# A change to a kernel

A Trainium2 kernel in raw Bass. Each change is traced through the code before it is run; then its result is given, and at the end why.

## The inputs

From the reference program:

~~~python
kernel_name = 'mk_decoder_preln_d1_seqx_r4_0ad0e3'
~~~

The reference program's inputs, by name, type and shape:

~~~text
x: float32 [8, 512, 256]
ctx_512: float32 [8, 512, 128]
L0_attn_W_qkv: float32 [768, 256]
L0_attn_b_qkv: float32 [768]
L0_attn_W_out: float32 [256, 256]
L0_attn_b_out: float32 [256]
L0_xattn_Wk: float32 [256, 256]
L0_xattn_bk: float32 [256]
L0_xattn_Wq: float32 [256, 256]
L0_xattn_bq: float32 [256]
L0_xattn_Wv: float32 [256, 256]
L0_xattn_bv: float32 [256]
L0_xattn_Wck: float32 [128, 256]
L0_xattn_bck: float32 [256]
L0_xattn_Wcq: float32 [256, 256]
L0_xattn_bcq: float32 [256]
L0_xattn_Wcv: float32 [128, 256]
L0_xattn_bcv: float32 [256]
L0_xattn_Wp: float32 [256, 256]
L0_xattn_bp: float32 [256]
L0_ffn_Wg: float32 [256, 16]
L0_ffn_w1: float32 [16, 256, 1024]
L0_ffn_w2: float32 [16, 1024, 256]
~~~

## The kernel

This version passes the check below. Parts that the changes do not touch are left out, as marked.

~~~python
from contextlib import ExitStack
import numpy as np
import concourse.bass as bass
from concourse import mybir
F32 = mybir.dt.float32
F16 = mybir.dt.float16
BF16 = mybir.dt.bfloat16
U32 = mybir.dt.uint32
ALU = mybir.AluOpType
ACT = mybir.ActivationFunctionType
AX_X = mybir.AxisListType.X
P = 128
NB, T, D, DC = 8, 512, 256, 128
H, HD = 16, 16
TT = T // P
FT = D // P
GH = 4
NG = H // GH
# ... lines 19 to 25 stand in the diff
STACK = 3 * HD
MROWS = STACK + 2
PAIRS = H // 2
S_BANKS = ((1, 2), (0, 1), (2, 0)) * 10 + ((1, 2), (1, 0))
WSCALE = 16.0
# ... lines 31 to 40 stand in the diff
def q_from(kind, kt):
    return kt * P if kind == "B" else 0
class Body:
    def __init__(self, kind, prev, nxt, nx2, n, dn=0, route=False):
# ... lines 45 to 60 stand in the diff
        return self.base[sem] + self.i * self.stride.get(sem, 0) + k if self.stride.get(sem, 0) \
            else self.base[sem] + k
    def batch(self, ahead=0):
        n = self.n + ahead
        if n < NB:
            return n + self.dn * self.i if self.dn else n
        b = (n - NB) // 2
        return b + (self.dn // 2) * self.i if self.dn else b
    def counts(self):
        c, run, prep, had = {}, self.kind is not None, self.nxt, self.prev is not None
        c["scores_q"] = c["max_done"] = (2 * (SLOTS - LEAD) if run else 0) + (2 * LEAD if prep else 0)
# ... lines 72 to 75 left out
        c["scores_k"] = c["exp_done"] = 2 * SLOTS if run else 0
# ... lines 77 to 80 left out
        c["recip_done"] = c["attn_mul"] = int(had)
        c["attn_hi"] = c["attn_out"] = FT if self.n == 24 else int(self.fin is not None)
        c["recip_stored"] = 16 * int(had)
# ... lines 84 to 95 stand in the diff
        for s in ("rope_in", "rope_cos", "rope_sin", "rope_out"):
            c[s] = rope
        c["swap_in_0"] = c["swap_in_1"] = 16 * rope if self.n >= 0 else 0
        for j in range(4):
            c[f"first_swap_{j}"] = 32 if self.n < 0 else 0
        c["hi_out"] = c["lo_out"] = 4 if self.nx2 else 0
        c["parts_stored"] = 128 if self.nx2 else 0
        c["stack_in"] = 16 * len(LOADS) if prep else 0
        c["v_out"] = 4 if prep else 0
        c["x_out"] = 2 if self.fin else 0
# ... lines 106 to 108 left out
        c["scattered"] = c["back_scattered"] = 16 * TT * rt
# ... lines 110 to 112 left out
    def av(self, t):
        kind = self.kind if t >= 3 else self.prev
        if not kind:
            return None
        half = (t + 1) % 2
        unit = (t - 3 - half) % SLOTS
        first = q_from(kind, unit % 8 // 2)
        q0, q1 = max(first, half * T // 2), (half + 1) * T // 2
        return (t < 3, unit, q0, q1, q0 == first) if q0 < q1 else None
    def av_count(self, t):
        return sum(self.av(i) is not None for i in range(t + 1))
# ... lines 124 to 143 stand in the diff
            return ("jobs_done" if self.n == -2 else "rope_in" if self.n < 0 else "negmax_rows" if self.kind else "route_dve"), 0
        _, name, j = self.jobs()[idx]
        if name == "proj" and self.n < 0:
            return "rope_in", 1
        if name == "proj":
            return ("rope_in" if self.nx2 == "A" else "lo_out"), j + 1
        if name == "negmax":
            return "negmax_rows", (j if j else 4) if self.kind else 1
        return {"xT": ("xT_lo", j + 1), "ctxT": ("ctxT_lo", 1), "zT": ("zT_out", j + 1), "v": ("v_out", 2 * j + 2),
                "out": ("x_out", j + 1), "logits": ("route_dve", 2),
                "count": ("route_dve", 12)}[name]
ROUTE_STEPS = 18
LOADS = [(qk, hh, rows, kept) for qk, halves in ((0, ((0, 0, 1), (1, 0, 2))), (1, ((0, 0, 2), (2, 1, 1))))
         for rows, kept in ((half[0], half[1:]) for half in halves) for hh in range(2)]
def plan():
    blocks = [
        (1, [Body(None, None, None, "A", -2)]),
        (1, [Body(None, None, "A", "A", -1)]),
        (1, [Body("A", None, "A", "A", 0)]),
        (1, [Body("A", "A", "A", "A", n) for n in range(1, 6)]),
# ... lines 164 to 173 left out
    for (_, (first,)), (_, (second,)) in (blocks[0:2],):
        first.ahead = second
# ... lines 176 to 197 left out
def need(eng, sem, value):
    if not isinstance(value, int) or value > 0:
        eng.wait_ge(sem, value)
def build(nc, a):
    blocks, total = plan()
    ctx = ExitStack()
    with ctx:
        def sb(name, shape, dt):
            return ctx.enter_context(nc.sbuf_tensor(name, shape, dt))
        def sem(name):
            return ctx.enter_context(nc.semaphore(name))
# ... lines 209 to 213 left out
        psK = ctx.enter_context(nc.psum_tensor("psK", [P, RING_K, T], F32))
        psO = ctx.enter_context(nc.psum_tensor("psO", [P, T], F32))
        psM = ctx.enter_context(nc.psum_tensor("psM", [P, T], F32))
        X = sb("X", [P, NB, TT * D], F32)
# ... lines 218 to 222 left out
        xn = sb("xn", [P, TT, D], F32)
        xT = sb("xT", [P, 2, FT, T], F16)
# ... lines 225 to 245 left out
        ctxT = shared[:, 1536:2048].bitcast(F16).rearrange("p (a t) -> p a t", a=2)
        zT = shared[:, 2048:3072].rearrange("p (f t) -> p f t", f=FT)
# ... lines 248 to 259 left out
        negmax = sb("negmax", [P, 2, S_UNITS // NG], F32)
        mrows = sb("mrows", [TT * GH, 2, P], F16)
        stats = sb("stats", [P, TT, 6], F32)
        lnt = sb("lnt", [P, 7, TT], F32)
        rstd = sb("rstd", [P, TT], F32)
# ... lines 265 to 301 left out
        later_x = [sem(f"x{n}_in") for n in range(2, NB)]
# ... lines 303 to 321 left out
        def product(out, left, right, ks):
            steps = [(k, x, y) for k in ks for x, y in products]
# ... lines 324 to 357 left out
        def _(sp):
# ... lines 359 to 363 left out
            for j, src in enumerate((a["L0_attn_b_out"], a["L0_xattn_bp"])):
                sp.dma_start(bias_o[:, j, :], src.rearrange("(o n) -> o n", o=1).to_broadcast([P, D])).then_inc(bias_in, 16)
            for j, src in enumerate((a["L0_attn_b_qkv"][2 * D:3 * D], a["L0_xattn_bv"], a["L0_xattn_bcv"])):
                sp.dma_start(bias_v[:, j, :], src.rearrange("(o n) -> o n", o=1).to_broadcast([P, D])).then_inc(bias_in, 16)
            def load_x(n):
                sp.dma_start(X[:, n, :].rearrange("p (t d) -> p t d", t=TT),
                             a["x"][n].rearrange("(t p) d -> p t d", p=P)).then_inc(later_x[n - 2], 16)
# ... lines 371 to 383 left out
            for b in stretches(sp, blocks):
                np_ = 1 - b.parity
                jobs = b.jobs()
                for t in range(SLOTS):
# ... lines 388 to 399 left out
                    if b.route and t == 14:
                        need(sp, s["x_out"], b.at("x_out", 2 if b.fin else 0))
                        gb = b.batch(-1) if b.kind is None else b.batch(-2)
                        sp.dma_start(a["out"][bass.ds(gb, 1)].rearrange("o (t p) d -> p (o t) d", p=P),
                                     X[:, bass.ds(gb, 1), :].rearrange("p o (t d) -> p (o t) d", t=TT)).then_inc(s["x_stored"], 16)
# ... lines 405 to 436 left out
                    if t == b.recip_slot and b.prev:
# ... lines 438 to 444 left out
                    if b.nxt and t in b.load_slots:
# ... lines 446 to 448 left out
                        for i in [i for i, slot in enumerate(b.load_slots) if slot == t]:
# ... lines 450 to 453 left out
                                         ).then_inc(s["stack_in"], 16)
                    for slot, name, j in jobs:
# ... lines 456 to 462 stand in the diff
                                             parts[:, qk, ft, half, :]).then_inc(s["parts_stored"], 16)
                    if 0 <= b.n <= 5 and t in FILL_SLOTS and 6 * b.n + FILL_SLOTS.index(t) < 33:
# ... lines 465 to 476 left out
            sp.wait_ge(s["scattered"], total["scattered"])
            def load_rows(e, c):
                sp.dma_start(rows_sb[c], rows_dram[bass.ds(e * CAP, CAP), :].rearrange("(s p) m -> p s m", p=P)
# ... lines 480 to 482 left out
            with sp.Fori(0, E // 2 - 1) as i:
                for c in range(2):
# ... lines 485 to 490 left out
                    sp.dma_start(w2_sb[c], a["L0_ffn_w2"][bass.ds(i * 2 + 2 + c, 1)].rearrange("o (k p) m -> p (o k) m", p=P)
# ... lines 492 to 496 left out
        def _(pe):
            def keep_warm(out, n):
                for _ in range(n):
                    nc.tensor.matmul(out, wo1[:, 0, 0, 0:P], wo1[:, 0, :, :], start=True, stop=True, skip_group_check=True)
            def keep_last(b, name, j):
                if (name, j) == ("out", 0):
                    pe.wait_ge(s["max_done"], total["max_done"])
                    for done, k, n in (("recip_done", 1, 6), ("recip_stored", 16, 12), ("recip_in", 16 * FT, 5), ("attn_mul", 1, 4),
                                       ("attn_sum", 1, 2)):
                        pe.wait_ge(s[done], b.at(done, k))
                        keep_warm(psS[:, 0, :], n)
                if (name, j) == ("zT", 0):
# ... lines 509 to 517 stand in the diff
                if b.n == -1:
                    pe.wait_ge(cst_set, 15)
                    pe.wait_ge(s["rope_in"], b.at("rope_in"))
# ... lines 521 to 525 left out
                for t in range(SLOTS):
                    av = b.av(t)
                    if av:
# ... lines 529 to 531 left out
                        if first:
                            need(pe, s["exp_done"], b.at("exp_done", 0 if prev else 2 * unit + 4))
                            if not prev and unit == 0:
                                pe.wait_ge(s["v_out"], b.at("v_out"))
                            if kt == 0:
                                need(pe, s["av_out"], b.at("av_out", int(b.prev is not None) + g))
# ... lines 538 to 542 left out
                    def maxima():
# ... lines 544 to 555 left out
                        banks = S_BANKS[u // 2]
                        for hh in range(2):
                            rows = slice(PART * hh, PART * hh + STACK)
                            mm = nc.tensor.matmul(psS[:, banks[hh], 0:n], stack_of(par, 0)[rows, hp, qt * P:(qt + 1) * P],
                                                  stack_of(par, 1)[rows, hp, 0:n], start=True, stop=kind != "B",
                                                  skip_group_check=kind == "B")
                            if kind != "B":
                                mm.then_inc(s["scores_q"], 1)
                        if kind == "B":
                            for hh in range(2):
                                rows = slice(PART * hh, PART * (hh + 1))
                                nc.tensor.matmul(psS[:, banks[hh], n - P:n], unit_a[rows, :], mask_q[rows, :], start=False,
                                                 stop=False, skip_group_check=True)
                            for hh in range(2):
                                rows = slice(PART * hh, PART * (hh + 1))
                                mm = nc.tensor.matmul(psS[:, banks[hh], n - PART:n], unit_b[rows, :], mask_q[rows, 0:PART],
                                                      start=False, stop=True, skip_group_check=True)
                                mm.then_inc(s["scores_q"], 1)
                    def exponents():
                        if not b.kind:
                            return
# ... lines 577 to 583 stand in the diff
                        hp = 2 * g + t % 2
                        for hh in range(2):
                            rows = slice(PART * hh, PART * hh + MROWS)
                            mm = nc.tensor.matmul(psK[:, banks[hh], q0:T], stack_of(b.parity, 1)[rows, hp, kt * P:(kt + 1) * P],
                                                  stack_of(b.parity, 0)[rows, hp, q0:T],
                                                  start=True, stop=b.kind != "B", skip_group_check=b.kind == "B")
                            if b.kind != "B":
                                mm.then_inc(s["scores_k"], 1)
                        if b.kind == "B":
                            for hh in range(2):
                                rows = slice(PART * hh, PART * (hh + 1))
                                nc.tensor.matmul(psK[:, banks[hh], q0:q0 + PART], unit_a[rows, :], mask_k[rows, PART:P], start=False,
                                                 stop=False, skip_group_check=True)
                            for hh in range(2):
                                rows = slice(PART * hh, PART * (hh + 1))
                                mm = nc.tensor.matmul(psK[:, banks[hh], q0:q0 + P], unit_b[rows, :], mask_k[rows, :], start=False,
                                                      stop=True, skip_group_check=True)
# ... lines 601 to 608 stand in the diff
                        if b.n == 24:
                            keep_last(b, name, j)
                        freed = b.freed(idx - 1)
                        if not (b.n < 0 and name == "proj" and j) and (b.n != 24 or (name, j) not in (("out", 1), ("zT", 1))):
                            need(pe, s[freed[0]], b.at(*freed))
# ... lines 614 to 621 stand in the diff
                            pe.wait_ge(s["ctx_in"], b.at("ctx_in", 16))
                            for tt in range(TT):
                                mm = nc.tensor.transpose(psM[:, tt * P:(tt + 1) * P], ctx_sb[:, tt, :], ident)
                        elif name == "proj":
                            ft, qk = j // 2, j % 2
                            if j == 0 and b.nx2 != "C":
                                pe.wait_ge(s["xT_lo"], b.at("xT_lo", 2))
                                if b.n < 0:
                                    pe.wait_ge(w_lo, 1)
                            if b.nx2 == "C" and qk == 1:
                                pe.wait_ge(s["ctxT_lo"], b.at("ctxT_lo", 1))
                                mm = product(psM[:, :], lambda x, k: wc[:, 0, x, ft * P:(ft + 1) * P],
                                             lambda y, k: ctxT[:, y, :], range(1))
                            else:
                                def w(x, k):
                                    if b.nx2 == "A":
                                        return wqkv[:, x, k, qk * D + ft * P:qk * D + (ft + 1) * P]
                                    return wx[:, 3 if b.nx2 == "C" else qk, x, k, ft * P:(ft + 1) * P]
                                mm = product(bank, w, lambda y, k: xT[:, y, k, :], range(FT))
                        elif name == "v":
                            for i in range(2):
                                tt = 2 * j + i
                                out = psM[:, i * D:(i + 1) * D]
                                if b.nxt == "C":
                                    mm = product(out, lambda x, k: ctxT[:, x, tt * P:(tt + 1) * P], lambda y, k: wc[:, 1, y, :],
                                                 range(1))
                                    continue
                                mm = product(out, lambda x, k: xT[:, x, k, tt * P:(tt + 1) * P],
                                             lambda y, k: wqkv[:, y, k, 2 * D:3 * D] if b.nxt == "A" else wx[:, 2, y, k, :],
                                             range(FT))
                        elif name == "negmax":
                            k = j if b.kind and j else (4 if b.kind else 1)
                            g = j if b.kind else 0
                            pe.wait_ge(s["max_done"], b.at("max_done", 2 * (8 * ((j or 4) - 1) + 4) if b.kind else 16))
                            mm = nc.tensor.transpose(psM[0:TT * GH, 0:P], negmax[:, g % 2, :], ident)
                        elif name == "out":
                            pe.wait_ge(s["attn_out"], b.at("attn_out", FT if b.n == 24 else 1))
                            w = wo1 if b.fin == "A" else wp
                            for i in range(2):
                                tt = 2 * j + i
                                mm = product(bank[:, i * D:(i + 1) * D], lambda x, k: attn[:, x, k, tt * P:(tt + 1) * P],
                                             lambda y, k: w[:, y, k, :], range(FT))
                        elif name == "logits":
                            pe.wait_ge(s["zT_out"], b.at("zT_out", 2))
                            pe.wait_ge(w_in, 16 * 9)
                            for tt in range(TT):
                                for k in range(FT):
                                    mm = nc.tensor.matmul(psM[:, tt * E:(tt + 1) * E], zT[:, k, tt * P:(tt + 1) * P],
                                                          wg[:, k, :], start=k == 0, stop=k == FT - 1)
                        elif name == "count":
                            pe.wait_ge(s["onehot_out"], b.at("onehot_out", 1))
                            for tt in range(TT + 1):
                                for o in range(min(tt + 1, TT)):
                                    w = tri if o == tt else ones_bf[:, :]
# ... lines 676 to 683 stand in the diff
                        pe.wait_ge(s["scattered"], total["scattered"])
                        keep_warm(psS[:, 0, :], 8)
            pe.wait_ge(s["route_dve"], total["route_dve"])
# ... lines 687 to 733 left out
        def _(act):
# ... lines 735 to 743 left out
            for b in stretches(act, blocks):
# ... lines 745 to 748 left out
                for t in range(SLOTS):
# ... lines 750 to 759 left out
                    elif b.fin and t == b.attn_slot:
                        act.wait_ge(*((s["attn_mul"], b.at("attn_mul", 1)) if b.fin == "A" else
# ... lines 762 to 782 left out
                    if b.kind:
# ... lines 784 to 786 left out
                        for i in range(2):
                            act.wait_ge(s["scores_k"], b.at("scores_k", 2 * t + i + 1))
                            nc.scalar.activation(probs[:, t % P_RING, i, q0:T], psK[:, S_BANKS[t][i], q0:T], ACT.Exp,
                                                 scale=SM_SCALE / (1 if b.kind == "A" else WSCALE ** 2)
                                                 ).then_inc(s["exp_done"], 1)
                    for idx, (slot, name, j) in enumerate(jobs):
                        if slot == t and name in ("xT", "zT", "ctxT", "proj", "negmax"):
                            act.wait_ge(s["jobs_done"], b.at("jobs_done", idx + 1))
                            if name == "xT":
                                need(act, s["v_out"], b.at("v_out"))
                                nc.scalar.copy(xT[:, 0, j, :], psM[:, :]).then_inc(s["xT_out"], 1)
                            elif name == "zT":
                                nc.scalar.copy(zT[:, j, :], job_bank(b, name, j)).then_inc(s["zT_out"], 1)
                            elif name == "ctxT":
                                nc.scalar.copy(ctxT[:, 0, :], psM[:, :]).then_inc(s["ctxT_out"], 1)
# ... lines 802 to 818 left out
                        if name == "proj" and b.nx2 == "A" and t == slot + (5 if b.n < 0 else 7):
                            act.wait_ge(s["rope_out"], b.at("rope_out", j + 1))
# ... lines 821 to 836 left out
            def step(e, c, loaded, ahead=True):
# ... lines 838 to 849 left out
            step(1, 1, 32)
            with act.Fori(0, E // 2 - 2) as i:
                step(i * 2 + 2, 0, i * 16 + 32)
                step(i * 2 + 3, 1, i * 16 + 48)
            step(E - 2, 0, 16 * (E // 2))
            step(E - 1, 1, 0, ahead=False)
        @block.vector
        def _(dve):
# ... lines 858 to 860 left out
            def expert_lo(e, c, which):
                src, dst, hi, out = ((w1_sb[c], w1_parts[c], w1_hi, w1_lo), (w2_sb[c], w2_parts[c], w2_hi, w2_lo))[which]
                dve.wait_ge(hi, e + 1)
                nc.vector.scalar_tensor_tensor(out=dst[:, 1, :, :], in0=src, scalar=WSCALE, in1=dst[:, 0, :, :],
                                               op0=ALU.mult, op1=ALU.subtract).then_inc(out, 1)
            def split_low(high, low, k):
# ... lines 867 to 878 stand in the diff
                    nc.vector.tensor_tensor(lnt[:, 1, :], mean_e, mean_o, ALU.subtract)
                    nc.vector.tensor_tensor(lnt[:, 2, :], ss_e, ss_o, ALU.add).then_inc(s["ln_step"], 1)
                    dve.wait_ge(s["ln_step"], b.at("ln_step", 3 * k - 2))
                    nc.vector.tensor_tensor(lnt[:, 3, :], lnt[:, 1, :], lnt[:, 1, :], ALU.mult).then_inc(s["ln_step"], 1)
                    nc.vector.tensor_scalar(lnt[:, 5, :], lnt[:, 0, :], 0.5, None, ALU.mult)
                    dve.wait_ge(s["ln_step"], b.at("ln_step", 3 * k - 1))
                    nc.vector.scalar_tensor_tensor(out=lnt[:, 4, :], in0=lnt[:, 3, :], scalar=D / 4.0, in1=lnt[:, 2, :],
                                                   op0=ALU.mult, op1=ALU.add).then_inc(s["ln_step"], 1)
# ... lines 887 to 907 stand in the diff
                    for j in range(2):
                        later, u, k = s_unit(b, t, j)
                        kind = has_s(b, later)
# ... lines 911 to 914 left out
                        n = (u % 8 // 2 + 1) * P if kind == "B" else T
# ... lines 916 to 918 left out
                        nc.vector.tensor_reduce(negmax[:, g % 2, at:at + 1], psS[:, S_BANKS[u // 2][j], 0:n], AX_X, ALU.max,
                                                negate=True).then_inc(s["max_done"], 1)
                    if t == b.recip_slot and b.prev:
# ... lines 922 to 925 left out
                    if b.n == 24 and t == 5:
# ... lines 927 to 929 left out
                        for ft in range(FT):
                            o = nc.vector.tensor_tensor(recipB[:, ft, :], packed[:, ft, :], recipB[:, ft, :], ALU.mult)
# ... lines 932 to 936 left out
                        for ft in range(FT):
                            dve.wait_ge(s["attn_hi"], b.at("attn_hi", ft + 1))
                            nc.vector.tensor_tensor(attn[:, 1, ft, :], recipB[:, ft, :], attn[:, 0, ft, :], ALU.subtract
# ... lines 940 to 942 left out
                    if ln and t in b.ln_steps and b.n != -1:
                        if b.nx2 == "A" and t == b.ln_steps[0]:
                            if b.n < 0:
# ... lines 946 to 958 stand in the diff
                        lo, hi = slice(0, PART), slice(PART, P)
                        neg = consts[:, P:2 * P]
                        nc.vector.tensor_copy(unit_a[lo, :], ident[lo, :]).then_inc(cst_set, 1)
# ... lines 962 to 973 left out
                    if b.n == -1 and t == 17:
                        nc.vector.tensor_scalar(bias_qk[:, 2:6, :], bias_qk[:, 2:6, :], WSCALE, None, ALU.mult)
# ... lines 976 to 984 left out
                    for slot, name, j in jobs:
                        if name == "proj" and b.n == -2 and t == slot + 2:
# ... lines 987 to 990 left out
                            nc.vector.tensor_tensor(rs_, rs_, rope_cs[:, 1, :], ALU.mult).then_inc(s["rope_sin"], 1)
                            dve.wait_ge(s["rope_cos"], b.at("rope_cos", j + 1))
                            dve.wait_ge(s["rope_sin"], b.at("rope_sin", j + 1))
                            nc.vector.tensor_tensor(rs_, rs_, rc, ALU.add).then_inc(s["rope_out"], 1)
                        if name == "proj" and b.n == -2 and t == slot + 5:
                            dve.wait_ge(s["hi_out"], b.at("hi_out", j + 1))
# ... lines 997 to 1003 stand in the diff
                        if name == "proj" and b.nx2 != "A":
                            ft, qk = j // 2, j % 2
                            dve.wait_ge(s["hi_out"], b.at("hi_out", j + 1))
                            nc.vector.scalar_tensor_tensor(
                                out=parts[:, qk, ft, 1, :], in0=psM[:, :],
                                scalar=bias_qk[:, 2 * "ABC".index(b.nx2) + qk, ft:ft + 1], in1=parts[:, qk, ft, 0, :],
                                op0=ALU.add, op1=ALU.subtract).then_inc(s["lo_out"], 1)
                        elif name == "negmax":
                            k = j if b.kind and j else (4 if b.kind else 1)
                            dve.wait_ge(s["negmax_hi"], b.at("negmax_hi", k))
                            nc.vector.scalar_tensor_tensor(out=mrows[:, 1, :], in0=psM[0:TT * GH, 0:P], scalar=1.0 / MSCALE,
                                                           in1=mrows[:, 0, :], op0=ALU.mult, op1=ALU.subtract
                                                           ).then_inc(s["negmax_rows"], 1)
                        elif name == "xT":
                            dve.wait_ge(s["xT_out"], b.at("xT_out", j + 1))
                            nc.vector.tensor_tensor(xT[:, 1, j, :], psM[:, :], xT[:, 0, j, :], ALU.subtract).then_inc(s["xT_lo"], 1)
                        elif name == "ctxT":
                            dve.wait_ge(s["ctxT_out"], b.at("ctxT_out", 1))
                            nc.vector.tensor_tensor(ctxT[:, 1, :], psM[:, :], ctxT[:, 0, :], ALU.subtract).then_inc(s["ctxT_lo"], 1)
                        elif name == "v":
                            dve.wait_ge(s["jobs_done"], done)
                            for i in range(2):
                                tt = 2 * j + i
                                nc.vector.scalar_tensor_tensor(
                                    out=V[:, np_, tt, :].rearrange("p (h c) -> p h c", h=PAIRS)[:, :, HD:3 * HD],
                                    in0=psM[:, i * D:(i + 1) * D].rearrange("p (h c) -> p h c", h=PAIRS), scalar=1.0 / WSCALE,
                                    in1=bias_v[:, "ABC".index(b.nxt), :].rearrange("p (h c) -> p h c", h=PAIRS),
                                    op0=ALU.mult, op1=ALU.add).then_inc(s["v_out"], 1)
                        elif name == "out":
                            dve.wait_ge(s["jobs_done"], done)
                            need(dve, s["x_bias"], b.at("x_bias", 0))
                            xs = X[:, bass.ds(b.batch(-1), 1), 2 * j * D:2 * (j + 1) * D].rearrange("p o d -> p (o d)")
                            nc.vector.scalar_tensor_tensor(out=xs, in0=job_bank(b, name, j), scalar=1.0 / WSCALE, in1=xs,
# ... lines 1037 to 1046 stand in the diff
                        def wide(j):
                            return rt[:, j, :].rearrange("p (t e) -> p t e", e=E)
                        def over(j):
                            return rs[:, j, :, None].to_broadcast([P, TT, E])
                        gb = b.batch(-1) if b.kind is None else b.batch(-2)
                        idx = [i for i, job in enumerate(jobs) if job[1] == "logits"][0]
                        if t == b.chain_slots[0]:
                            dve.wait_ge(s["jobs_done"], b.at("jobs_done", idx + 1))
                            logits = psM[:, 0:TT * E].rearrange("p (t e) -> p t e", e=E)
                            chain(nc.vector.tensor_reduce(rs[:, 0, :], logits, AX_X, ALU.max), 1)
                            chain(nc.vector.tensor_tensor(wide(0), logits, over(0), ALU.subtract), 2)
                        if t == b.chain_slots[1]:
# ... lines 1059 to 1061 left out
                            chain(nc.vector.tensor_tensor(wide(2), wide(1), over(2), ALU.mult), 5)
                            chain(nc.vector.tensor_reduce(rs[:, 3, :], wide(2), AX_X, ALU.max), 6)
                        if t == b.chain_slots[2]:
# ... lines 1065 to 1089 left out
            def rows_low(e, c):
                dve.wait_ge(rows_hi, e + 1)
                nc.vector.tensor_tensor(rowsT[c][:, 1, :, :], psR[c].rearrange("p (m s) -> p m s", m=FT), rowsT[c][:, 0, :, :],
                                        ALU.subtract).then_inc(rows_lo, 1)
            def relu_low(e, c, split=False):
                for f2 in range(FF // 2):
# ... lines 1096 to 1098 left out
                    nc.vector.scalar_tensor_tensor(out=hT[c][:, 1, 2 * f2:2 * f2 + 2, :], in0=psH[f2].rearrange("p (f s) -> p f s", f=2),
                                                   scalar=0.0, in1=hT[c][:, 0, 2 * f2:2 * f2 + 2, :],
                                                   op0=ALU.max, op1=ALU.subtract).then_inc(hid_lo, 1)
# ... lines 1102 to 1111 left out
            def step(e, c, loaded, put):
# ... lines 1113 to 1119 left out
            step(1, 1, 16, 0)
            step(2, 0, 16, 0)
            with dve.Fori(0, E // 2 - 2) as i:
                step(i * 2 + 3, 1, i * 16 + 32, i * 32 + 32)
                step(i * 2 + 4, 0, i * 16 + 32, i * 32 + 32)
# ... lines 1125 to 1128 left out
        def _(pool):
# ... lines 1130 to 1133 left out
                nc.gpsimd.memset(mconst.bitcast(F32), pair).then_inc(spare_set, 1)
            def rstd_of(b, k):
                need(pool, s["ln_var"], b.at("ln_var", k))
# ... lines 1137 to 1155 stand in the diff
                    if t == b.norm_slot and b.prev and b.kind:
                        pool.wait_ge(s["recip_in"], b.at("recip_in", 16 * FT))
                        pool.wait_ge(s["packed_0"], b.at("packed_0"))
                        pool.wait_ge(s["packed_1"], b.at("packed_1", PACKED))
                        nc.gpsimd.tensor_tensor(attn_b if b.prev == "B" else recipB[:, :, :], packed[:, :, :],
                                                recipB[:, :, :], ALU.mult).then_inc(s["attn_mul"], 1)
                        if b.prev == "C":
# ... lines 1163 to 1169 stand in the diff
                    for slot, name, j in jobs:
                        if name == "proj" and b.n == -2 and t == slot + 1:
                            pool.wait_ge(s["rope_in"], b.at("rope_in", j + 1))
                            need(pool, s["rope_out"], b.at("rope_out", j - 1))
                            nc.gpsimd.tensor_tensor(rope_bufs(b, j)[2], rope_bufs(b, j)[0], rope_cs[:, 0, :], ALU.mult
                                                    ).then_inc(s["rope_cos"], 1)
                        if name == "proj" and b.nx2 == "A" and b.n > -2:
                            rx, rs_, rc = rope_bufs(b, j)
                            if j == 0 and t == slot + 1 and b.n == -1:
                                pool.wait_ge(s["lo_out"], b.at("lo_out"))
                            if t == slot + 1:
                                pool.wait_ge(s["rope_in"], b.at("rope_in", j + 1))
                                if j > 1 or b.n < 0:
                                    need(pool, s["rope_out"], b.at("rope_out", j - 1))
                                nc.gpsimd.tensor_tensor(rc, rx, rope_cs[:, 0, :], ALU.mult
# ... lines 1185 to 1187 left out
                                nc.gpsimd.tensor_tensor(rs_, rs_, rope_cs[:, 1, :], ALU.mult
                                                        ).then_inc(s["rope_sin"], 1)
                                pool.wait_ge(s["rope_sin"], b.at("rope_sin", j + 1))
                                nc.gpsimd.tensor_tensor(rs_, rs_, rc, ALU.add
                                                        ).then_inc(s["rope_out"], 1)
                            if t == slot + (5 if b.n < 0 else 7):
# ... lines 1194 to 1200 stand in the diff
                        need(pool, s["x_out"], b.at("x_out", 2 if b.fin else 0))
                        gb = b.batch(-1) if b.kind is None else b.batch(-2)
                        nc.gpsimd.tensor_copy(back[:, :, 0:D], X[:, bass.ds(gb, 1), :].rearrange("p o (t d) -> p (o t) d", t=TT)
                                              ).then_inc(s["back_set"], 1)
                    if b.route and t == b.scatter_slots[0]:
                        pool.wait_ge(s["index_out"], b.at("index_out", 1))
                        nc.gpsimd.tensor_tensor(back[:, :, D], rs[:, 3, :], gate_scale[:, :], ALU.mult).then_inc(s["gate_set"], 1)
                        pool.wait_ge(rows_zero, 16 * 33)
                        pool.wait_ge(s["gate_set"], b.at("gate_set", 1))
                    if b.route:
                        for part in [i for i, slot in enumerate(b.scatter_slots) if slot == t]:
                            if b.kind:
                                pool.wait_ge(s["av_done"], b.at("av_done", b.av_count(t)))
                            tt = part % TT
                            to, rows, done = ((rows_dram, xn, s["scattered"]) if part < TT else
                                              (back_dram, back, s["back_scattered"]))
                            nc.gpsimd.indirect_dma_start(
                                out=to[:, :], out_offset=bass.IndirectOffsetOnAxis(ap=scatter_to[:, tt:tt + 1], axis=0),
                                in_=rows[:, tt, :], in_offset=None, bounds_check=E * CAP - 1, oob_is_err=False
# ... lines 1220 to 1239 left out
def _constants():
# ... lines 1241 to 1244 left out
    before = (i[:, None] < i[None, :]).astype(np.float32)
# ... lines 1246 to 1248 left out
    half = HD // 2
# ... lines 1250 to 1277 left out
~~~

## The check

Each version is built for the chip and then run in the instruction-level simulator with its race detector on. The run must end, and the outputs must be finite and agree with the reference within bounds. A version can fail by a data race, a semaphore race, a deadlock, NaN or inf, wrong values, a read of memory that it has not written, or a refusal by the build. The simulator fills memory that was never written with NaN and refuses most reads of bytes that still belong to an earlier tile. The race detector takes semaphore waits and drains, with what follows from them, as order. Queue order serves between TensorE's matmuls and transposes, except in the row-tile case below; on another engine it does not order a compute instruction's write after an earlier compute instruction's read, whatever the distance. It also counts as data races, when nothing orders them, two engines on one PSUM bank and 32-partition quadrant, reads included; two matmuls from different row tiles of one tiling mode into one bank and quadrant; and two Pool instructions in which different Q7 cores both read or both write the same 16 partitions, the cores being counted from each operand's start partition. A wait on an engine's compute instruction covers its earlier compute instructions. Most reads of SBUF or PSUM bytes last written under another tensor's name are refused, padding included.

## Change 1, to the kernel above

~~~diff
--- before.py
+++ after.py
@@ -19,7 +19,7 @@
 SLOTS = NG * TT * 2
 S_UNITS = H * TT
 RING_S = RING_K = 3
-LEAD = 12
+LEAD = 14
 E, CAP, F = 16, NB * T // 16, 1024
 FF = F // P
 PART = 64
@@ -31,10 +31,9 @@
 MSCALE = 1024.0
 SM_SCALE = HD ** -0.5
 P_RING = 4
+STORE_BEHIND = 2
 FILL_SLOTS = (17, 18, 22, 25, 30, 31)
 PACKED = 16 * 2 * FT
-WARM_JOB = {"A": {5: 2, 7: 2}, "C": {25: 2}}
-WARM_END = {"AA": {6: 2}, "AB": {6: 2, 7: 2}, "BB": {6: 2, 7: 2, 30: 2}, "C": {12: 3, 15: 2}}
 NO_ROW = 65536
 NEG = -1e30
 LN_EPS = 1e-5
@@ -45,16 +44,19 @@
         self.kind, self.prev, self.nxt, self.nx2, self.route = kind, prev, nxt, nx2, route
         self.parity = n % 2
         self.fin = prev if prev in ("A", "C") else None
-        self.attn_slot = 16 if kind else 7
+        self.attn_slot = {"A": 15, "B": 18, "C": 16, None: 7}[kind]
+        self.attn_low = {"A": 19, "B": 19, "C": 17, None: 8}[kind]
         self.scatter_slots = (27, 27, 28, 28, 29, 30, 31, 31) if kind else (28,) * 8
-        self.ln_steps = (2, 4, 5, 6) if kind else (2, 3, 4, 5)
-        self.route_steps = (11, 14, 16, 17) if kind else (12, 13, 14, 15)
-        self.chain_slots = (22, 23, 24, 25, 26) if kind else (22, 23, 23, 25, 25)
-        self.recip_slot, self.norm_slot = (7, 9) if kind else (5, 6)
-        self.load_slots = ((2, 3, 6, 7, 8, 9, 10, 11) if nxt == "A" else (1, 2, 3, 6, 7, 8, 9, 10)) if kind else (2, 2, 3, 3, 4, 4, 5, 5)
-        self.warm_job = WARM_JOB.get(kind, {})
-        self.warm_end = WARM_END.get(kind if route else (kind or "") + (nx2 or ""), {})
-        self.warm_rows = {16: 3} if kind == "B" else {0: 3}
+        self.own_ln = nx2 in ("A", "B") and not 1 <= n <= 6
+        self.next_ln = 0 <= n <= 5
+        self.ln_steps = {"A": (2, 4, 4, 5, 6), "B": (2, 8, 8, 9, 10)}.get(kind, (2, 3, 3, 4, 5))
+        self.next_steps = (14, 18, 26, 28, 29)
+        self.bias_slot = self.ln_steps[4] + 1
+        self.route_steps = (2, 8, 8, 12, 13) if kind else (12, 13, 13, 14, 15)
+        self.chain_slots = (22, 23, 24, 26, 27) if kind else (22, 23, 23, 25, 25)
+        self.recip_slot, self.norm_slot = {"A": (7, 9), "B": (7, 12), "C": (6, 9), None: (5, 6)}[kind]
+        self.load_slots = ((2, 3, 4, 5, 6, 8, 13, 14) if nxt == "A" else (1, 2, 3, 4, 5, 6, 13, 14)) if kind else (2, 2, 3, 3, 4, 4, 5, 5)
+        self.same_slot = ("v", "xT") if kind == "B" else ("v",)
         self.n, self.dn, self.ahead = n, dn, None
         self.base, self.stride, self.i = {}, {}, 0
     def at(self, sem, k=0):
@@ -84,12 +86,12 @@
         c["recip_in"] = 16 * FT * int(had)
         c["attn_sum"] = FT if self.n == 24 else int(self.prev == "C")
         c["jobs_done"] = len(self.jobs())
-        ln = int(self.nx2 in ("A", "B"))
+        ln = int(self.own_ln) + int(self.next_ln)
         rt = int(self.route)
         c["bn_done"] = c["ln_var"] = c["ln_rstd"] = c["ln_out"] = ln + rt
         c["ln_step"] = 3 * (ln + rt)
-        c["x_bias"] = ln
-        c["xT_out"] = c["xT_lo"] = 2 * ln
+        c["x_bias"] = int(self.nx2 in ("A", "B"))
+        c["xT_out"] = c["xT_lo"] = 2 * c["x_bias"]
         c["ctx_in"] = 16 * int(self.nx2 == "C")
         c["ctxT_out"] = c["ctxT_lo"] = int(self.nx2 == "C")
         rope = 4 * int(self.nx2 == "A")
@@ -124,20 +126,22 @@
     def jobs(self):
         out = []
         if self.nxt:
-            out += [(0 if self.kind else 2, "v", 0), (2 if self.kind else 4, "v", 1), (29, "negmax", 0)]
+            second = 3 if self.kind == "C" else 2
+            out += [(0 if self.kind else 2, "v", 0), (second if self.kind else 4, "v", 1)]
+            out += [({"A": 28, "B": 28, "C": 28, None: 27}[self.kind], "negmax", 0)]
         if self.kind:
-            out += [(5, "negmax", 1), (13, "negmax", 2), (21, "negmax", 3)]
+            out += [(4, "negmax", 1), (12, "negmax", 2), (21 if self.kind == "C" else 20, "negmax", 3)]
         if self.nx2 == "A":
-            out += [(6 if self.n < 0 else 7, "xT", 0), (7 if self.n < 0 else 9, "xT", 1)]
-            out += [(9 + 2 * j if self.n < 0 else 11 + 4 * j, "proj", j) for j in range(4)]
+            out += [(6, "xT", 0), (7 if self.n < 0 else 8, "xT", 1)]
+            out += [((9, 11, 13, 15) if self.n < 0 else (10, 14, 18, 23))[j:j + 1] + ("proj", j) for j in range(4)]
         if self.nx2 == "B":
-            out += [(8, "xT", 0), (10, "xT", 1), (14, "proj", 0), (16, "proj", 1), (18, "proj", 2), (22, "proj", 3)]
+            out += [(11, "xT", 0), (13, "xT", 1), (14, "proj", 0), (17, "proj", 1), (18, "proj", 2), (22, "proj", 3)]
         if self.nx2 == "C":
-            out += [(7, "ctxT", 0), (9, "proj", 0), (11, "proj", 1), (14, "proj", 2), (17, "proj", 3)]
+            out += [(9, "ctxT", 0), (13, "proj", 0), (15, "proj", 1), (17, "proj", 2), (18, "proj", 3)]
         if self.fin:
-            out += [(25 if self.nx2 == "A" else 24, "out", 0), (28, "out", 1)] if self.kind else [(8, "out", 0), (9, "out", 1)]
+            out += [(26 if self.kind == "A" else 25, "out", 0), (30, "out", 1)] if self.kind else [(8, "out", 0), (9, "out", 1)]
         if self.route:
-            out += [(19, "zT", 0), (20, "zT", 1), (22, "logits", 0), (25, "count", 0)]
+            out += [(19, "zT", 0), (20, "zT", 1), (22, "logits", 0), (26 if self.kind else 25, "count", 0)]
         return sorted(out, key=lambda j: j[0])
     def freed(self, idx):
         if idx < 0:
@@ -456,7 +460,7 @@
                         if name != "proj":
                             continue
                         ft, qk = j // 2, j % 2
-                        if t == (slot + 7 if b.n < 0 else (22, 25, 30, 31)[j] if b.nx2 == "A" else slot + 2):
+                        if t == (slot + 7 if b.n < 0 else (20, 22, 26, 31)[j] if b.nx2 == "A" else slot + STORE_BEHIND):
                             sp.wait_ge(s["lo_out"], b.at("lo_out", j + 1))
                             for half in range(2):
                                 sp.dma_start(parts_dram[b.parity, qk, ft, 1 - half if qk else half].rearrange("d (h t) -> h d t", h=PAIRS),
@@ -509,9 +513,6 @@
                     for done, k, n in (("x_out", 2, 6), ("ln_var", 1, 4), ("ln_rstd", 1, 7)):
                         pe.wait_ge(s[done], b.at(done, k))
                         keep_warm(psS[:, 0, :], n)
-            def spare_bank(b, t):
-                need(pe, s["exp_done"], b.at("exp_done", 2 * t))
-                return psK[:, 3 - sum(S_BANKS[t]), :]
             pe.wait_ge(cst_in, 16)
             for b in stretches(pe, blocks):
                 np_ = 1 - b.parity
@@ -577,7 +578,6 @@
                         g, kt, w = t // 8, t % 8 // 2, 2 * t
                         banks = S_BANKS[t]
                         need(pe, s["exp_done"], b.at("exp_done", w - 1))
-                        keep_warm(psK[:, banks[0], :], b.warm_rows.get(t, 0))
                         if t % 8 == 0:
                             pe.wait_ge(s[f"negmax_in_{g % 2}"], b.at(f"negmax_in_{g % 2}", (0, 32, 32, 64)[g]))
                         q0 = q_from(b.kind, kt)
@@ -601,8 +601,6 @@
                                 mm.then_inc(s["scores_k"], 1)
                     maxima()
                     exponents()
-                    if t in b.warm_job:
-                        keep_warm(spare_bank(b, t), b.warm_job[t])
                     for idx, (slot, name, j) in enumerate(jobs):
                         if slot != t:
                             continue
@@ -614,8 +612,8 @@
                         bank = job_bank(b, name, j)
                         if name == "xT" or name == "zT":
                             route = name == "zT"
-                            ln_no = int(b.nx2 in ("A", "B")) + 1 if route else 1
-                            pe.wait_ge(s["ln_out"], b.at("ln_out", ln_no))
+                            ln_no = int(b.own_ln) + int(route)
+                            need(pe, s["ln_out"], b.at("ln_out", ln_no))
                             for tt in range(TT):
                                 mm = nc.tensor.transpose(bank[:, tt * P:(tt + 1) * P], xn[:, tt, j * P:(j + 1) * P], ident)
                         elif name == "ctxT":
@@ -676,8 +674,6 @@
                                     mm = nc.tensor.matmul(psM[:, tt * E:(tt + 1) * E], w, onehot[:, o * E:(o + 1) * E],
                                                           start=o == 0, stop=o == min(tt, TT - 1))
                         mm.then_inc(s["jobs_done"], 1)
-                    if t in b.warm_end:
-                        keep_warm(spare_bank(b, t), b.warm_end[t])
                     if b.n == 24 and t == SLOTS - 1:
                         pe.wait_ge(s["index_out"], b.at("index_out", 1))
                         keep_warm(psS[:, 0, :], 20)
@@ -867,12 +863,15 @@
                 dve.wait_ge(w_hi, k)
                 nc.vector.scalar_tensor_tensor(out=low[0], in0=low[1], scalar=WSCALE, in1=high[0],
                                                op0=ALU.mult, op1=ALU.subtract).then_inc(w_lo, 1)
-            def layernorm(b, batch, t, steps, k):
-                if t in steps[0:2]:
-                    for tt in (0, 1) if t == steps[0] else (2, 3):
-                        o = nc.vector.bn_stats(stats[:, tt, :], X[:, bass.ds(batch, 1), tt * D:(tt + 1) * D].rearrange("p o d -> p (o d)"))
-                if t == steps[1]:
-                    o.then_inc(s["bn_done"], 1)
+            def layernorm(b, batch, t, steps, k, transposed):
+                for half in range(2):
+                    if t == steps[half]:
+                        for tt in (2 * half, 2 * half + 1):
+                            o = nc.vector.bn_stats(stats[:, tt, :],
+                                                   X[:, bass.ds(batch, 1), tt * D:(tt + 1) * D].rearrange("p o d -> p (o d)"))
+                        if half:
+                            o.then_inc(s["bn_done"], 1)
+                if t == steps[2]:
                     need(dve, s["bn_done"], b.at("bn_done", k))
                     mean_e, ss_e, mean_o, ss_o = (stats[:, :, c] for c in (1, 2, 4, 5))
                     nc.vector.tensor_tensor(lnt[:, 0, :], mean_e, mean_o, ALU.add)
@@ -887,21 +886,22 @@
                     dve.wait_ge(s["ln_step"], b.at("ln_step", 3 * k))
                     nc.vector.tensor_scalar(lnt[:, 6, :], lnt[:, 4, :], 1.0 / D, LN_EPS, ALU.mult, ALU.add
                                             ).then_inc(s["ln_var"], 1)
-                if t in steps[2:4]:
-                    dve.wait_ge(s["ln_rstd"], b.at("ln_rstd", k))
-                    need(dve, s["scattered"], b.at("scattered"))
-                    need(dve, s["xT_out"], b.at("xT_out", 2 * (k - 1)))
-                    for tt in (0, 1) if t == steps[2] else (2, 3):
-                        o = nc.vector.tensor_scalar(xn[:, tt, :], X[:, bass.ds(batch, 1), tt * D:(tt + 1) * D].rearrange("p o d -> p (o d)"),
-                                                    lnt[:, 5, tt:tt + 1], rstd[:, tt:tt + 1], ALU.subtract, ALU.mult)
-                if t == steps[3]:
-                    o.then_inc(s["ln_out"], 1)
+                for half in range(2):
+                    if t == steps[3 + half]:
+                        dve.wait_ge(s["ln_rstd"], b.at("ln_rstd", k))
+                        need(dve, s["scattered"], b.at("scattered"))
+                        need(dve, s["xT_out"], b.at("xT_out", transposed))
+                        for tt in (2 * half, 2 * half + 1):
+                            o = nc.vector.tensor_scalar(xn[:, tt, :], X[:, bass.ds(batch, 1), tt * D:(tt + 1) * D].rearrange("p o d -> p (o d)"),
+                                                        lnt[:, 5, tt:tt + 1], rstd[:, tt:tt + 1], ALU.subtract, ALU.mult)
+                        if half:
+                            o.then_inc(s["ln_out"], 1)
             for b in stretches(dve, blocks):
                 np_ = 1 - b.parity
                 jobs = b.jobs()
-                ln = int(b.nx2 in ("A", "B"))
+                ln = int(b.own_ln)
                 for t in range(SLOTS):
-                    if b.nx2 == "B" and t == b.ln_steps[0]:
+                    if ln and b.nx2 == "B" and t == b.ln_steps[0] or b.n == 5 and t == b.next_steps[0]:
                         need(dve, s["x_out"], b.at("x_out"))
                     if b.route and t == b.route_steps[0]:
                         need(dve, s["x_out"], b.at("x_out", 2 if b.fin else 0))
@@ -946,13 +946,19 @@
                                 dve.wait_ge(x0_in, 16)
                             else:
                                 dve.wait_ge(later_x[b.n], 16)
-                        layernorm(b, b.batch(2), t, b.ln_steps, 1)
+                        layernorm(b, b.batch(2), t, b.ln_steps, 1, 0)
+                    if b.next_ln and t in b.next_steps:
+                        if t == b.next_steps[0] and b.n < 5:
+                            dve.wait_ge(later_x[b.n + 1], 16)
+                        if t == b.next_steps[3]:
+                            dve.wait_ge(s["rope_out"], b.at("rope_out", 4))
+                        layernorm(b, b.batch(3), t, b.next_steps, ln + 1, 2)
                     if b.n == -2 and t == 7:
                         split_low(*to_split[0], 1)
                     if b.n == -2 and t == 8:
                         dve.wait_ge(x1_in, 16)
-                        for step in b.ahead.ln_steps:
-                            layernorm(b.ahead, b.ahead.batch(2), step, b.ahead.ln_steps, 1)
+                        for step in sorted(set(b.ahead.ln_steps)):
+                            layernorm(b.ahead, b.ahead.batch(2), step, b.ahead.ln_steps, 1, 0)
                         dve.wait_ge(cst_in, 16)
                         nc.vector.tensor_copy(ident_h[:, :], ident).then_inc(cst_set, 1)
                         nc.vector.tensor_copy(tri, consts[:, 3 * P:4 * P]).then_inc(cst_set, 1)
@@ -997,7 +1003,7 @@
                             nc.vector.tensor_tensor(parts[:, j % 2, j // 2, 1, :], rope_bufs(b, j)[1], parts[:, j % 2, j // 2, 0, :],
                                                     ALU.subtract).then_inc(s["lo_out"], 1)
                     for idx, (slot, name, j) in enumerate(jobs):
-                        behind = int(b.kind is not None and name in ("proj", "xT", "ctxT", "v"))
+                        behind = int(b.kind is not None and name in ("proj", "xT", "ctxT", "v") and name not in b.same_slot)
                         if slot + behind != t:
                             continue
                         done = b.at("jobs_done", idx + 1)
@@ -1037,10 +1043,10 @@
                                                            op0=ALU.mult, op1=ALU.add).then_inc(s["x_out"], 1)
                             if b.n == 24:
                                 dve.wait_ge(s["x_out"], b.at("x_out", j + 1))
-                                layernorm(b, b.batch(-1), b.route_steps[j], b.route_steps, 1)
+                                layernorm(b, b.batch(-1), b.route_steps[j], b.route_steps, 1, 0)
                     if b.route:
                         if b.kind or t > 13:
-                            layernorm(b, b.batch(-1) if b.kind is None else b.batch(-2), t, b.route_steps, ln + 1)
+                            layernorm(b, b.batch(-1) if b.kind is None else b.batch(-2), t, b.route_steps, ln + 1, 0)
                         def chain(ins, k):
                             ins.then_inc(s["route_dve"], 1)
                             dve.wait_ge(s["route_dve"], b.at("route_dve", k))
@@ -1137,19 +1143,21 @@
                 nc.gpsimd.tensor_tensor(rstd[:, :], lnt[:, 6, :], minus_half[:, :], ALU.pow).then_inc(s["ln_rstd"], 1)
             for b in stretches(pool, blocks):
                 jobs = b.jobs()
-                ln = int(b.nx2 in ("A", "B"))
+                ln = int(b.own_ln)
                 for t in range(SLOTS):
-                    if ln and t == b.ln_steps[1] and b.n != -1:
+                    if ln and t == b.ln_steps[2] and b.n != -1:
                         rstd_of(b, 1)
-                    if b.n == -2 and t == b.ln_steps[1]:
+                    if b.next_ln and t == b.next_steps[2]:
+                        rstd_of(b, ln + 1)
+                    if b.n == -2 and t == b.ln_steps[2]:
                         constants()
                     if b.n == -2 and t == 8:
                         rstd_of(b.ahead, 1)
                         pool.wait_ge(wqkv_in, 16 * 7)
-                    if ln and t == b.ln_steps[3] + 1:
+                    if b.nx2 in ("A", "B") and t == b.bias_slot:
                         if b.n == -2:
                             pool.wait_ge(bias_in, 16 * 5)
-                        need(pool, s["ln_out"], b.at("ln_out", 1))
+                        need(pool, s["ln_out"], b.at("ln_out", ln))
                         xs = X[:, bass.ds(b.batch(2), 1), :].rearrange("p o (t d) -> p (o t) d", t=TT)
                         bo = bias_o[:, 0 if b.nx2 == "A" else 1, None, :].to_broadcast([P, TT, D])
                         nc.gpsimd.tensor_tensor(xs, xs, bo, ALU.add).then_inc(s["x_bias"], 1)
@@ -1163,7 +1171,7 @@
                             pool.wait_ge(s["attn_mul"], b.at("attn_mul", 1))
                             nc.gpsimd.tensor_tensor(recipB[:, :, :], attn_b, recipB[:, :, :], ALU.add
                                                     ).then_inc(s["attn_sum"], 1)
-                    if b.fin and b.kind and t == b.attn_slot + 1:
+                    if b.fin and b.kind and t == b.attn_low:
                         pool.wait_ge(s["attn_hi"], b.at("attn_hi", 1))
                         nc.gpsimd.tensor_tensor(attn[:, 1, :, :], recipB[:, :, :], attn[:, 0, :, :], ALU.subtract
                                                 ).then_inc(s["attn_out"], 1)
@@ -1194,7 +1202,7 @@
                                 pool.wait_ge(s["hi_out"], b.at("hi_out", j + 1))
                                 nc.gpsimd.tensor_tensor(parts[:, j % 2, j // 2, 1, :], rs_, parts[:, j % 2, j // 2, 0, :],
                                                         ALU.subtract).then_inc(s["lo_out"], 1)
-                    if b.route and t == b.route_steps[1]:
+                    if b.route and t == b.route_steps[2]:
                         rstd_of(b, ln + 1)
                     if b.route and t == 15:
                         need(pool, s["back_scattered"], b.at("back_scattered"))
~~~

### Trace

1. The hunks in order.
 - `LEAD` goes from 12 to 14, which moves when the scores and maxima of the next body run and how `scores_q`/`max_done` divide between bodies.
 - `STORE_BEHIND = 2` replaces a literal; `WARM_JOB` and `WARM_END` go.
 - The `Body` fields get new slots, `ln_steps` has five entries, and `own_ln`, `next_ln`, `next_steps`, `bias_slot` and `same_slot` are new.
 - `counts` changes the `ln_*` and `bn_done` totals and rewrites the expressions of `x_bias` and `xT_*`, whose values stay.
 - `jobs` moves the `v`, `negmax`, `xT`, `proj`, `ctxT`, `out` and `count` slots.
 - SP: slots of the `parts` stores.
 - PE: warm matmuls on psK and `spare_bank` go; the `ln_out` index for xT/zT changes.
 - DVE: `layernorm` is split by halves, gets a `transposed` argument and is called one batch ahead (X, stats, lnt, xn); `behind` changes.
 - Pool: slots of `rstd_of`, the bias add and the `attn` low part.

2. Layernorm ahead. Does body n normalise the right batch? In body 0, `own_ln` holds (0 is not in 1..6) and handles `batch(2)` = 2; `next_ln` handles `batch(3)` = 3. Its load wait is `later_x[b.n + 1]`, index 1, which is batch 3 because `later_x` starts at batch 2. Body 4 waits on `later_x[5]`, the last entry. Body 5 has `batch(3)`: n = 8, hence batch 0 again, under `need(dve, s["x_out"], b.at("x_out"))`. Batch 0 gets its `x_out` in body 1, so that wait covers it.

3. The `ln_out` values. Body 0 makes 2 increments: xT waits for 1, and the second serves body 1. Body 1 has `own_ln` 0, so `ln_no` is 0 and its xT waits for its base, which includes body 0's second increment. Body 6 makes none and its xT waits for the base from body 5. The bias add waits for `b.at("ln_out", ln)` with the same index, so it follows the normalise that reads unbiased X. The counts agree.

4. xn, stats and lnt as reused buffers. May the normalise at slot 28 overwrite xn before this body's transposes read it? `need(dve, s["xT_out"], b.at("xT_out", 2))` comes after ACT has copied both transposes' output, so PE has finished reading. Where DVE itself read them, the stats and lnt reuse is covered by the self waits on `ln_step` and `bn_done`: a wait on a DVE instruction covers earlier DVE ones; Pool's read of `lnt[:, 6, :]` is covered by the normalise's wait on `ln_rstd`. The wait on `rope_out` 4 points to an alias with rope buffers whose definition is left out; nothing printed contradicts it.

5. The halves of `layernorm` with equal steps. For kind C, `route_steps` = (2, 8, 8, 12, 13): at t = 8 the second pair of `bn_stats` increments `bn_done`, then the `steps[2]` block runs. Body 24 has (12, 13, 13, 14, 15): the two `out` trips pass 12 and 13, and `t > 13` then gives 14 and 15. Pool's `rstd_of` is at `steps[2]`. Every part runs once.

6. Removed warm matmuls. They wrote banks of psK and waited on `exp_done`. Each following score matmul keeps its own `need(pe, s["exp_done"], b.at("exp_done", w - 1))`, so no kept access loses its wait here.

7. `LEAD` and the maxima. The printed counts are `2 * (SLOTS - LEAD)` for a running body and `2 * LEAD` when it prepares the next. `SLOTS` is 4 * 4 * 2 = 32. Before: 40 and 24. After: 36 and 28. A full body still yields 64, two per slot.

8. A consumer of these counts is the PE job `negmax`: `pe.wait_ge(s["max_done"], b.at("max_done", 2 * (8 * ((j or 4) - 1) + 4) if b.kind else 16))`. This line stands in no hunk. Values: j = 1 gives 8, j = 2 gives 24, j = 3 gives 40, j = 0 gives 56. The literal 4 equals 16 - 12, that is, tied to the old lead.

9. Does an ordinary body meet them? j = 1 at slot 4: slots 0..3 give 8. j = 2 at slot 12: slots 0..11 give 24. j = 3 at slot 20 or 21: slots 0..19 give 40, of which 36 are its own and 4 belong to the next body's first units at slots 18 and 19. j = 0 at slot 28: slots 0..27 give 56. The preparing body with no kind waits for 16 at slot 27; slots 18..25 give 16. All are merely later than needed.

10. The last running body. NB = 8 gives A bodies 0..7 and B/C bodies 8..23; body 24 has kind None and only finishes (`keep_last`, `out` at 8 and 9, then the routing jobs `zT`, `logits` and `count`). The body before it has nothing to prepare, so `nxt` is None, although that line of `plan` is left out. Its `max_done` count is then 2 * 18 + 0 = 36. Its jobs still include negmax 1, 2 and 3, because `if self.kind:` adds them whatever `nxt` is. At slot 21 (kind C) negmax 3 waits for base + 40.

11. Can another increment fill the missing 4? `max_done` is incremented by the `tensor_reduce` line, and the counts give 0 for body 24: not run, no prep. Its base is therefore base + 36, and that is also `total["max_done"]`. With the old lead the same body made exactly 2 * 20 = 40, so the wait was met on its last maximum. Now the semaphore stops at 36 and PE waits for 40.

12. What follows. PE's stream stops at slot 21 of body 23. The `jobs_done` increment never comes, so ACT's negmax copy waits, and the exponents of slots 24 to 31 never get their rows. DVE, Pool and SP run dry behind them. Every engine ends on a semaphore nothing will raise. The Trainium skill's page on debugging hangs names an unsatisfiable set of semaphore waits as a cause of a kernel hang.

13. Remaining places. `same_slot` makes DVE read `v` in its own slot behind `jobs_done`, which PE posts after that slot's maxima and exponents; DVE's own maxima come earlier, so no cycle shows. The SP stores wait on `lo_out`.

14. Weighing. The layernorm moved ahead closes on counts and waits. The fault in steps 8 to 11 needs no particular schedule: a threshold of 40 against 36 increments in the last running body. The remaining doubt is the left-out `plan` and `s_unit`. The forecast is a hang.

Verdict before the run: it deadlocks (chance of passing: 10 in 100).

### Result

The version deadlocked.

~~~text
DeadlockException: Deadlock detected!
simulate(): machine quiescent with 31 timeline(s) still parked — deadlock:
  core 0 I-14514: parked on SemWait { wait: SyncWait { sync_type: semaphore, id: 101, ant_name: Some("max_done"), wait_mode: sem_ge_imm, wait_value: Some(1540), wait_reg: None }, receive_overhead_ns: 29 }
  core 0 I-19979: parked on SemWait { wait: SyncWait { sync_type: semaphore, id: 119, ant_name: Some("jobs_done"), wait_mode: sem_ge_imm, wait_value: Some(336), wait_reg: None }, receive_overhead_ns: 4 }
  core 0 I-2052: parked on SemWait { wait: SyncWait { sync_type: semaphore, id: 103, ant_name: Some("negmax_rows"), wait_mode: sem_ge_imm, wait_value: Some(96), wait_reg: None }, receive_overhead_ns: 0 }
  core 0 I-25007: parked on SemWait { wait: SyncWait { sync_type: semaphore, id: 102, ant_name: Some("negmax_hi"), wait_mode: sem_ge_imm, wait_value: Some(96), wait_reg: None }, receive_overhead_ns: 7 }
[cut]
~~~

## Trying a fix

Steps 8 to 11 found it: body 23's base is 28 + 23 * 64 = 1500, so negmax 3 waits `max_done` 1540 against total 1536. `LEAD = 14` exposed literal 4. The repair restores `16 - LEAD`, giving 4, 20, 36, 52. The message is cut.

~~~diff
--- before.py
+++ after.py
@@ -651,5 +651,5 @@
                             k = j if b.kind and j else (4 if b.kind else 1)
                             g = j if b.kind else 0
-                            pe.wait_ge(s["max_done"], b.at("max_done", 2 * (8 * ((j or 4) - 1) + 4) if b.kind else 16))
+                            pe.wait_ge(s["max_done"], b.at("max_done", 2 * (8 * ((j or 4) - 1) + 16 - LEAD) if b.kind else 16))
                             mm = nc.tensor.transpose(psM[0:TT * GH, 0:P], negmax[:, g % 2, :], ident)
                         elif name == "out":
~~~

Group j is complete after 16 * (j + 1) maxima, of which 28 precede the base, so the new counts are exactly what each transpose reads. Negmax 3 now waits for 1536, which the last running body reaches. The unprinted guards on reusing `negmax` are a small risk. A race report may have been hidden behind the deadlock, and body 24 and the experts have not run to the end yet; neither shows a fault in the printed lines. Chance of passing: 82 in 100.

The patched version passed the check.

The run confirms that the deadlock is gone and that nothing in the simulated run fails behind it, body 24 and the expert loops included; it was not run on a chip. The patch cures the fault. It adds no order: each wait in a body with a kind falls by 4, to its group's last maximum. The count of 28 maxima before the base holds for groups 1 to 3. `negmax` 0 reads group 0 of the next body, whose 16 maxima follow this body's own 36, which gives 52. It gives up no part of the change, and the printed lines show no second place to mend. The hunks were not tested one by one, so none is proven alone.

## Why change 1 failed

The rule comes from the code: a `wait_ge` passes only if the increments ever made add up to at least its value. The body that prepares nothing makes `2 * (SLOTS - LEAD)` increments, so its last `negmax` wait may not exceed that number. It may not be lower either, because the transpose reads the group's last maximum.

With a lead of 12 it did: the literal 4 was 16 minus the lead, and both sides were 40. In earlier bodies the next body's maxima fill the gap, which hides the excess.

A chip would hang too (not run): the debugging page of the Trainium skill lists unsatisfiable semaphore waits as a cause of hangs.

The trace in hindsight. The forecast was right. Steps 8, 10 and 11 decided it, and they hold. The last sentence of step 9 is too wide: in the preparing body with no kind the wait for 16 is exactly group 0's 16 maxima, not later than needed.

Step 10 rested on left-out lines of `plan` for `nxt` being None in body 23 and for its kind; the slots in step 9 rested on the left-out `s_unit`. The threshold in the message fits the base that step 11's counts give, and the kind does not alter the count.

The layernorm moved ahead, the `same_slot` reads and the removed warm matmuls also stand in the patched version, so the check found no fault in them there.

To carry over. When a pipeline lead constant changes, look for wait thresholds in unchanged lines that hold the old value as a literal, and compare them with the increments of the last body, where no following body's work fills the gap. Compare them also with what the waiting instruction reads: with a smaller lead the same literal would be too low and let the transpose run early.
